# A change to a kernel

A Trainium2 kernel in Tile. Each change is traced through the code before it is run; then its result is given, and at the end why.

## The inputs

From the reference program:

~~~python
kernel_name = 'mk_xattn_ffn_d1_seqx_r4_08d96b'
~~~

The reference program's inputs, by name, type and shape:

~~~text
x: float32 [16, 256, 256]
ctx_1024: float32 [16, 256, 256]
L0_xattn_w_q: float32 [256, 256]
L0_xattn_w_k: float32 [256, 256]
L0_xattn_w_v: float32 [256, 256]
L0_xattn_w_o: float32 [256, 256]
L0_ffn_q_node_w: float32 [15, 256]
L0_ffn_q_node_b: float32 [15]
L0_ffn_q_w1: float32 [16, 256, 64]
L0_ffn_q_b1: float32 [16, 64]
L0_ffn_q_w2: float32 [16, 64, 256]
L0_ffn_q_b2: float32 [16, 256]
L0_ffn_k_node_w: float32 [15, 256]
L0_ffn_k_node_b: float32 [15]
L0_ffn_k_w1: float32 [16, 256, 64]
L0_ffn_k_b1: float32 [16, 64]
L0_ffn_k_w2: float32 [16, 64, 256]
L0_ffn_k_b2: float32 [16, 256]
L0_ffn_v_node_w: float32 [15, 256]
L0_ffn_v_node_b: float32 [15]
L0_ffn_v_w1: float32 [16, 256, 64]
L0_ffn_v_b1: float32 [16, 64]
L0_ffn_v_w2: float32 [16, 64, 256]
L0_ffn_v_b2: float32 [16, 256]
~~~

## The kernel

This version passes the check below. Parts that the changes do not touch are left out, as marked.

~~~python
from contextlib import ExitStack
import concourse.bass as bass
import concourse.tile as tile
from concourse import mybir
from concourse.masks import make_identity
from concourse._compat import with_exitstack
FP = mybir.dt.float32
BF = mybir.dt.bfloat16
I32 = mybir.dt.int32
AF = mybir.ActivationFunctionType
ALU = mybir.AluOpType
AX = mybir.AxisListType
P = 128
NB, S, D = 16, 256, 256
T = NB * S
NH, DH = 16, 16
HR = 32
G = P // HR
HCH = NH // G
NF, NL, NN, HW = 3, 16, 15, 64
PB = 2
TP = PB * S
NP = NB // PB
NT = TP // P
DC = D // P
HC = NL * HW // P
NJ = T // P + NL // 2
NJ1 = NJ - NL // 2
EPS = 1e-5
MASKED = -1e30
@with_exitstack
def xattn_ffn(ctx: ExitStack, tc: tile.TileContext, x, ctxT, wq, wk, wv, wo,
              node_w, node_b, w1, b1, w2, b2, out):
    nc = tc.nc
    PS = bass.MemoryType.PSUM
    ET = mybir.EngineType
    const = ctx.enter_context(tc.tile_pool(name="const", bufs=1))
    xs = [nc.dram_tensor(f"xs_{f}", (NL * (P + T), D), FP, kind="Internal").ap() for f in range(NF)]
    ys = [nc.dram_tensor(f"ys_{f}", (NJ * P, D), FP, kind="Internal").ap() for f in range(NF)]
    xres = const.tile([P, T // P, D], FP, tag="xres", name="xres")
    ident = const.tile([P, P], FP, tag="ident", name="ident")
    make_identity(nc, ident)
    later = const.tile([P, S], FP, tag="later", name="later")
# ... lines 44 to 47 left out
    for e in range(2):
        for dst, n, row in ((own, DH, DH * e), (first, 1, DH * (1 - e))):
            t = const.tile([P, 1], FP, tag=f"rows{e}{n}", name=f"rows{e}{n}")
            with tc.tile_pool(name="setup", bufs=1) as pool:
                w = pool.tile([P, G, n], FP, tag=f"w{e}{n}", name=f"w{e}{n}")
# ... lines 53 to 58 left out
    for e in range(2):
        t = const.tile([P, 1], FP, tag=f"scaled{e}", name=f"scaled{e}")
        nc.vector.tensor_scalar(t, own[e], DH ** -0.5, None, ALU.mult)
        scaled.append(t)
    above = const.tile([P, P], BF, tag="above", name="above")
# ... lines 64 to 66 left out
    every = const.tile([P, P], BF, tag="every", name="every")
    nc.gpsimd.memset(every, 1.0)
    region = const.tile([P, NF, NL], FP, tag="region", name="region")
    nc.gpsimd.iota(region, pattern=[[0, NF], [P + T, NL]], base=P, channel_multiplier=0,
                   allow_small_or_imprecise_dtypes=True)
    number = []
    for e, (base, by) in enumerate(((0, 1), (2 * NJ - 1, -1), (0, 1))):
        t = const.tile([P, 1], FP, tag=f"number{e}", name=f"number{e}")
        nc.gpsimd.iota(t, pattern=[[0, 1]], base=base, channel_multiplier=by,
                       allow_small_or_imprecise_dtypes=True)
        number.append(t)
    nc.vector.tensor_scalar(number[0], number[0], 0.5, 0.25, ALU.mult, ALU.add)
    name_of = const.tile([P, 2, NL], FP, tag="name_of", name="name_of")
    nc.gpsimd.iota(name_of, pattern=[[0, 2], [1, NL]], base=0, channel_multiplier=0,
                   allow_small_or_imprecise_dtypes=True)
    leaves = const.tile([P, T // P, NF, NL], BF, tag="leaves", name="leaves")
    dest_i = const.tile([P, T // P, NF], I32, tag="dest_i", name="dest_i")
    ones = const.tile([P, NT * NF, 1], FP, tag="ones", name="ones")
    nc.gpsimd.memset(ones, 1.0)
    parts = const.tile([P, 2 * NT], FP, tag="parts", name="parts")
    nc.gpsimd.memset(parts, -1.0 / D)
    eps = const.tile([P, 2 * NT], FP, tag="eps", name="eps")
    nc.gpsimd.memset(eps, EPS)
    up = const.tile([P, NF, 2, NL], I32, tag="up", name="up")
    rounding = const.tile([P, NF, 2, NL], FP, tag="rounding", name="rounding")
    for k in range(2):
        nc.gpsimd.memset(rounding[:, :, k, :], float((k + 1) * P // 2 - 1))
    until = const.tile([P, NF, NL], FP, tag="until", name="until")
    follows = const.tile([P, NF, 2, NL], FP, tag="follows", name="follows")
    nc.gpsimd.memset(follows, 1.0)
    nc.gpsimd.memset(follows[:, :, :, 0:1], 0.0)
    past = const.tile([P, NF, 2, NL + 1], FP, tag="past", name="past")
    nc.gpsimd.memset(past[:, :, :, 0:1], 1.0)
    nb_sb = const.tile([P, 1], FP, tag="nb", name="nb_sb")
    nc.gpsimd.memset(nb_sb, 0.0)
    for e in range(2):
        nc.gpsimd.dma_start(out=nb_sb[HW * e:HW * e + NF * NN, :], in_=node_b.rearrange("o n -> n o"))
    leafw = ctx.enter_context(tc.tile_pool(name="leafw", bufs=2))
    AFTER = {"reuse_waits": "tile"}
    b1_sb = const.tile([P, NF, NL // 2, 2], FP, tag="b1", name="b1_sb")
    for h in range(2):
        for e in range(2):
            nc.gpsimd.dma_start(out=b1_sb[h * HW:(h + 1) * HW, :, :, e],
                                in_=b1[e * HW:(e + 1) * HW, :].rearrange("h (f c) -> h f c", f=NF))
    w1_sb, w2_sb = {}, {}
    def leaf_weights(f, pool, engine):
        w1_sb[f] = pool.tile([P, DC, NL * HW], FP, tag="w1", name=f"w1_{f}")
        engine.dma_start(out=w1_sb[f], in_=w1[f].rearrange("(c p) n -> p c n", p=P))
        w2_sb[f] = pool.tile([HW + 1, NL, D], FP, tag="w2", name=f"w2_{f}")
        engine.dma_start(out=w2_sb[f][0:HW], in_=w2[f].rearrange("(l h) n -> h l n", h=HW))
        engine.dma_start(out=w2_sb[f][HW:HW + 1], in_=b2[f:f + 1])
    nc.scalar.preload_act_table_set("natural_log_exp_and_others")
    late = ctx.enter_context(tc.tile_pool(name="late", bufs=2))
    def first_stage(stack):
        gone = stack.enter_context(tc.tile_pool(name="gone", bufs=2))
        one = stack.enter_context(tc.tile_pool(name="one", bufs=1))
        two = stack.enter_context(tc.tile_pool(name="two", bufs=2))
        three = stack.enter_context(tc.tile_pool(name="three", bufs=3))
        six = stack.enter_context(tc.tile_pool(name="six", bufs=6))
        ps = stack.enter_context(tc.tile_pool(name="ps_c", bufs=1, space=PS))
        banks = [[ps.tile([P, TP], FP, tag=f"b{i}{g}", name=f"bank{i}{g}") for g in range(G)] for i in range(2)]
        xts, cts = {}, {}
        def load_x(p):
            xts[p] = xres[:, p * NT:(p + 1) * NT, :]
            nc.sync.dma_start(out=xts[p], in_=x[p * TP:(p + 1) * TP, :].rearrange("(t p) d -> p t d", p=P))
        def load_ctx(p):
            cts[p] = gone.tile([P, DC, TP], FP, tag="ctx", name=f"ctx_{p}")
            nc.sync.dma_start(out=cts[p], in_=ctxT[:, p * TP:(p + 1) * TP].rearrange("(c p) t -> p c t", p=P))
        load_x(0)
        load_ctx(0)
        def weight(name, src):
            t = (one if name == "wo" else gone).tile([P, DC, src.shape[1]], FP, tag=name, bufs=1, name=name)
            nc.sync.dma_start(out=t, in_=src.rearrange("(c p) n -> p c n", p=P))
            return t
        wk_sb, wq_sb, wv_sb, wo_sb = (weight(n, w) for n, w in (("wk", wk), ("wq", wq), ("wv", wv), ("wo", wo)))
        nw_sb = one.tile([P, DC, HW], FP, tag="nw", name="nw")
# ... lines 143 to 145 left out
        for i in range(2):
            va = one.tile([P, NT, NH, HR], FP, tag=f"va{i}", name=f"va{i}")
# ... lines 148 to 150 left out
            mx = one.tile([P, 2, G, HR], FP, tag=f"mx{i}", name=f"mx{i}")
# ... lines 152 to 154 left out
        def bank():
            used[0] += 1
            return spots[0][(used[0] - 1) % len(spots[0])]
        qTs, kTs, aTs, xns, xnTs, gos, ways, sofar = {}, {}, {}, {}, {}, {}, {}, {}
        sums = one.tile([P, 2 * NT], FP, tag="sums", name="sums")
        negm = one.tile([P, 2 * NT], FP, tag="negm", name="negm")
        squares = one.tile([P, 2 * NT], FP, tag="squares", name="squares")
        def add_up(p, tiles):
            for t in tiles:
                junk = two.tile([P, D], BF, tag="junka", name=f"junks_{p}_{t}")
                nc.scalar.activation(junk, xts[p][:, t, :], AF.Identity, accum_out=sums[:, t:t + 1])
        def means(a, b):
            nc.vector.tensor_tensor(negm[:, a:b], sums[:, a:b], parts[:, a:b], ALU.mult)
        def spread(k, p, tiles):
            for t in tiles:
                junk = two.tile([P, D], BF, tag="junka", name=f"junkq_{k}_{p}_{t}")
                nc.scalar.activation(junk, xts[p][:, t, :], AF.Square, bias=negm[:, 4 * k + t:4 * k + t + 1],
                                     accum_out=squares[:, 4 * k + t:4 * k + t + 1])
        scales, logs = {}, {}
        def roots(a, b, name):
            n = b - a
            ve = three.tile([P, 2 * NT], FP, tag="ve", name=f"ve{name}")[:, 0:n]
            nc.vector.scalar_tensor_tensor(ve, squares[:, a:b], 1.0 / D, eps[:, a:b], ALU.mult, ALU.add)
            ln = three.tile([P, 2 * NT], FP, tag="ln", name=f"ln{name}")[:, 0:n]
            nc.scalar.activation(ln, ve, AF.Ln)
            y = three.tile([P, 2 * NT], FP, tag="y0", name=f"y0{name}")[:, 0:n]
            nc.scalar.activation(y, ln, AF.Exp, scale=-0.5)
            logs[0] = ve, y
        def rstd(a, b, name):
            ve, y = logs[0]
            t = three.tile([P, 2 * NT], FP, tag="yt", name=f"yt{name}")[:, 0:b - a]
            nc.vector.tensor_tensor(t, ve, y, ALU.mult)
            nc.vector.scalar_tensor_tensor(t, t, -0.5, y, ALU.mult, ALU.mult)
            rs = two.tile([P, 2 * NT], FP, tag="rs", name=f"rs{name}")
            nc.vector.scalar_tensor_tensor(rs[:, a:b], t, 1.5, y, ALU.add, ALU.mult)
            nm = two.tile([P, 2 * NT], FP, tag="nm", name=f"nm{name}")
            nc.vector.tensor_tensor(nm[:, a:b], negm[:, a:b], rs[:, a:b], ALU.mult)
            scales[0] = rs, nm
        def normalise(k, p, tiles, engine=nc.gpsimd):
            kind = "ab"[k]
            if tiles[0] == 0:
                pool = late if k else gone
                xns[kind, p] = pool.tile([P, NT, D], FP, tag="xn" + kind, bufs=1 + k, name=f"xn{kind}{p}")
            rs, nm = scales[0]
            for t in tiles:
                i = 4 * k + t
                engine.tensor_scalar(xns[kind, p][:, t, :], xts[p][:, t, :], rs[:, i:i + 1], nm[:, i:i + 1],
                                        ALU.mult, ALU.add)
        def turn(kind, p, h):
            if h == 0:
                xnTs[kind, p] = (one if kind == "b" else gone).tile([P, DC, TP], FP, tag="xnT" + kind, bufs=1,
                                                                    name=f"xnT{kind}_{p}")
            pt = bank().rearrange("p (c t) -> p c t", c=DC)
            for c in range(DC):
                for t in range(2):
                    nc.tensor.transpose(pt[:, c, t * P:(t + 1) * P], xns[kind, p][:, 2 * h + t, c * P:(c + 1) * P], ident)
            nc.scalar.copy(xnTs[kind, p][:, :, h * S:(h + 1) * S], pt)
        def project(p, m, w, src, dst, scale, bias):
            pk = bank()
            for d in range(DC):
                nc.tensor.matmul(pk, w[:, d, m * P:(m + 1) * P], src[:, d, :], start=(d == 0), stop=(d == DC - 1))
            for e in range(2):
                nc.scalar.activation(dst[:, 2 * m + e, :], pk, AF.Identity, scale=scale[e], bias=bias[e])
        def queries(p, m):
            if m == 0:
                qTs[p] = gone.tile([P, HCH, TP], FP, tag="xqT", name=f"xqT_{p}")
            project(p, m, wq_sb, xnTs["a", p], qTs[p], scaled, (0.0, 0.0))
        def keys(p, m):
            if m == 0:
                kTs[p] = two.tile([P, HCH, TP], FP, tag="xkT", name=f"xkT_{p}")
                aTs[p] = two.tile([P, DC, TP], FP, tag="aT", name=f"aT_{p}")
            project(p, m, wk_sb, cts[p], kTs[p], own, first)
        def values(p, h):
            pv = bank()
            for t in range(2):
                for d in range(DC):
                    at = (2 * h + t) * P
                    nc.tensor.matmul(pv[:, t * D:(t + 1) * D], cts[p][:, d, at:at + P], wv_sb[:, d, :],
                                     start=(d == 0), stop=(d == DC - 1))
            nc.scalar.copy(vas[p % 2][:, 2 * h:2 * h + 2, :, 0:DH], pv.rearrange("p (t h d) -> p t h d", t=2, d=DH))
        def residual(p, h):
            po = bank()
            for t in range(2):
                for d in range(DC):
                    at = (2 * h + t) * P
                    nc.tensor.matmul(po[:, t * D:(t + 1) * D], aTs[p][:, d, at:at + P], wo_sb[:, d, :],
                                     start=(d == 0), stop=(d == DC - 1))
            for t in range(2):
                xt = xts[p][:, 2 * h + t, :]
                nc.vector.tensor_tensor_reduce(xt, po[:, t * D:(t + 1) * D], xt, 1.0, 0.0, ALU.add, ALU.add,
                                               sums[:, NT + 2 * h + t:NT + 2 * h + t + 1])
        turned_nodes, backs = {}, {}
        def nodes(p, a=0, n=NT):
            w = n // 2 * P
            pn = bank()[:, 0:w]
            for d in range(DC):
                for e in range(2):
                    at = a * P + e * w
                    nc.tensor.matmul(pn[HW * e:HW * e + HW], nw_sb[:, d, :], xnTs["b", p][:, d, at:at + w],
                                     start=(d == 0), stop=(d == DC - 1), skip_group_check=True)
            tn = one.tile([P, D], FP, tag="tn", name=f"tn_{p}_{a}")
            nc.scalar.activation(tn[:, 0:w], pn, AF.Identity, bias=nb_sb)
            turned_nodes[p, a] = tn
        def back(p, a=0, n=NT):
            tn = turned_nodes.pop((p, a))
            pt = bank()[:, 0:n * HW].rearrange("p (j r) -> p j r", r=P)
            for j in range(n // 2):
                nc.tensor.transpose(pt[:, j, :], tn[:, j * P:(j + 1) * P], ident)
            gos[p, a] = two.tile([P, NT, NF * NN], FP, tag="go", name=f"go_{p}_{a}")[:, 0:n]
            for e in range(2):
                nc.vector.tensor_scalar(gos[p, a][:, e * n // 2:(e + 1) * n // 2], pt[:, :, HW * e:HW * e + NF * NN], 0.0, None, ALU.is_ge)
        def route(p, levels, a=0, n=NT):
            t0 = p * NT + a
            go = gos[p, a].rearrange("p t (f n) -> p (t f) n", f=NF)
            for k in levels:
                if k == 8:
                    nxt = leaves[:, t0:t0 + n].rearrange("p t f (k e) -> p (t f) k e", e=2)
                else:
                    nxt = two.tile([P, NT * NF, k, 2], FP, tag=f"w{2 * k}", name=f"way{2 * k}_{p}_{a}")[:, 0:n * NF]
                way = ways.pop((p, a)) if k > 1 else ones[:, 0:n * NF]
                nc.vector.tensor_tensor(nxt[:, :, :, 1], way, go[:, :, k - 1:2 * k - 1], ALU.mult)
                nc.vector.tensor_tensor(nxt[:, :, :, 0], way, nxt[:, :, :, 1], ALU.subtract)
                ways[p, a] = nxt.rearrange("p t n e -> p t (n e)")
        def add_leaves(p, a=0, n=NT):
            t0 = p * NT + a
            for t in range(t0, t0 + n + (t0 + n == T // P - 2)):
                sofar[t] = six.tile([P, NF * NL], BF, tag="sofar", name=f"sofar_{t}")
                if t == 0:
                    nc.gpsimd.memset(sofar[t], 0.0)
                else:
                    nc.gpsimd.tensor_tensor(sofar[t], sofar[t - 1],
                                            leaves[:, t - 1].rearrange("p f l -> p (f l)"), ALU.add)
        rows = []
        ranks = {}
        def tile_leaves(t):
            return leaves[:, t].rearrange("p f l -> p (f l)")
        def totals():
            t = T // P - 2
            bank_of_totals = bank()
            for i, b in enumerate((sofar[t], tile_leaves(t), tile_leaves(t + 1))):
                nc.tensor.matmul(bank_of_totals[:, 0:NF * NL], every, b, start=(i == 0), stop=(i == 2))
            sums_of = bank_of_totals[:, 0:NF * NL].rearrange("p (f l) -> p f l", f=NF)
            nc.vector.tensor_tensor(up, sums_of.unsqueeze(2).to_broadcast([P, NF, 2, NL]), rounding, ALU.add)
            sums_left.append(sums_of)
        sums_left = []
        def ends():
            nc.vector.tensor_tensor(until, sums_left[0], region, ALU.add)
        def counts(p, a=0, n=NT):
            t0 = p * NT + a
            pc = bank()[:, 0:n * NF * NL].rearrange("p (t l) -> p t l", t=n)
            for t in range(n):
                nc.tensor.matmul(pc[:, t, :], above, leaves[:, t0 + t].rearrange("p f l -> p (f l)"),
                                 start=True, stop=False)
                before = [sofar[t0 + t]] if t0 + t in sofar else [sofar[t0 + t - 1], tile_leaves(t0 + t - 1)]
                for i, b in enumerate(before):
                    nc.tensor.matmul(pc[:, t, :], every, b, start=False, stop=(i == len(before) - 1))
            rk = two.tile([P, NT, NF * NL], FP, tag="rk", name=f"rk_{t0}")[:, 0:n]
            nc.vector.tensor_tensor(rk, pc, region.rearrange("p f l -> p (f l)").unsqueeze(1)
# ... lines 313 to 316 left out
        def places(p, a=0, n=NT):
            t0 = p * NT + a
            nc.vector.tensor_reduce(dest_i[:, t0:t0 + n].rearrange("p t f -> p (t f)"), ranks.pop((p, a)), AX.X, ALU.max)
            rows.extend((f, t0 + t, xns["b", p][:, a + t, :]) for f in range(NF) for t in range(n))
            rows.sort(key=lambda r: r[0] if r[1] >= (NP - 2) * NT else -1)
        scatters, ending = {f: [] for f in range(NF)}, [False]
        zero = one.tile([P, D], FP, tag="tn", name="zero")
        nc.gpsimd.memset(zero, 0.0)
        def zeros():
            for f in range(NF):
                z = nc.gpsimd.dma_start(out=xs[f].rearrange("(l r) d -> r l d", l=NL)[0:P],
                                        in_=zero.unsqueeze(1).to_broadcast([P, NL, D]))
                tc.add_to_no_dep_group(f"xs_{f}", z.ins)
                scatters[f].append(z)
        def send(n):
            if ending[0]:
                n = min(n, sum(f == 0 or t < (NP - 2) * NT for f, t, _ in rows))
            for f, t, row in rows[:n]:
                s = nc.gpsimd.indirect_dma_start(
                    out=xs[f], out_offset=bass.IndirectOffsetOnAxis(ap=dest_i[:, t, f:f + 1], axis=0),
                    in_=row, in_offset=None)
                if scatters[f]:
                    tc.declare_no_dep(s.ins, group=f"xs_{f}", reason="each token has a row of its own")
                tc.add_to_no_dep_group(f"xs_{f}", s.ins)
                scatters[f].append(s)
            del rows[:n]
        at2, probabilities = {}, {}
        def maxima(bk, p, b, c):
            q, k = qTs[p][:, c, b * S:(b + 1) * S], kTs[p][:, c, b * S:(b + 1) * S]
            for qt in range(2):
                for g in range(G):
                    r = slice(HR * g, HR * g + HR)
                    nc.tensor.matmul(bk[g][:, qt * P:(2 * qt + 1) * P], q[r, qt * P:(qt + 1) * P],
                                     k[r, 0:(qt + 1) * P], start=True, stop=True)
            h = DH * (1 - c % 2)
            for g in range(G):
                for qt in range(2):
                    n = (qt + 1) * P
                    junk = two.tile([P, S], BF, tag="junk", name=f"junk_{p}_{b}_{c}_{qt}_{g}")
                    nc.vector.tensor_tensor_reduce(junk[:, 0:n], bk[g][:, qt * P:qt * P + n], later[:, S - n:], -1.0,
                                                   -MASKED, ALU.add, ALU.min, mxs[c % 2][:, qt, g, h:h + 1])
        def turn_max(bk, p, b, c):
            pm = bk[2][:, 0:S]
            for qt in range(2):
                nc.tensor.transpose(pm[:, qt * P:(qt + 1) * P], mxs[c % 2][:, qt].rearrange("p h r -> p (h r)"), ident)
            q = qTs[p][:, c, b * S:(b + 1) * S]
            nc.vector.tensor_tensor(q, pm, q, ALU.add)
        def probs(bk, p, b, c):
            q, k = qTs[p][:, c, b * S:(b + 1) * S], kTs[p][:, c, b * S:(b + 1) * S]
            for kt in range(2):
                for g in range(G):
                    r = slice(HR * g, HR * g + HR)
                    nc.tensor.matmul(bk[g][:, 0:3 * P].rearrange("p (k n) -> p k n", n=P)[:, kt:3 - kt:2 - kt, :],
                                     k[r, kt * P:(kt + 1) * P], q[r, kt * P:], start=True, stop=True)
            pT = two.tile([P, G, 3, P], FP, tag="pT", name=f"pT_{p}_{b}_{c}")
            pf = pT.rearrange("p g k n -> p g (k n)")
            for g in range(G):
                nc.scalar.activation(pf[:, g, :], bk[g][:, 0:3 * P], AF.Exp)
            probabilities[p, b, c] = pT
        def causal(p, b, c):
            pf = probabilities[p, b, c].rearrange("p g k n -> p g (k n)")
            nc.gpsimd.affine_select(out=pf[:, :, 0:S], in_=pf[:, :, 0:S], compare_op=ALU.is_ge, fill=0.0, base=0,
                                    pattern=[[0, G], [0, 2], [1, P]], channel_multiplier=-1)
        def weighted(bk, p, b, c):
            pT = probabilities.pop((p, b, c))
            av = bk[0][:, 0:S]
            for kt in range(2):
                for g in range(G):
                    r = slice(HR * g, HR * g + HR)
                    nc.tensor.matmul(av[r, kt * P:], vas[p % 2][:, 2 * b + kt, 8 * (c // 2) + 2 * g + c % 2, :],
                                     pT[:, g, kt:3 - kt:2 - kt, :],
                                     start=(kt == 0), stop=(kt == 1), skip_group_check=True)
            tv = two.tile([P, S // HR, HR], FP, tag="tv", name=f"tv_{p}_{b}_{c}")
            nc.vector.transpose(tv.rearrange("p n r -> p (n r)"), av)
            rd = three.tile([P, S // HR], FP, tag="rd", name=f"rd_{p}_{b}_{c}")
            nc.vector.reciprocal(rd, tv[:, :, DH])
            m, e = divmod(c, 2)
            if e == 0:
                at2[b, m] = two.tile([P, S // HR, 2, DH], FP, tag="at2", name=f"at2_{p}_{b}_{m}")
# ... lines 396 to 398 left out
        def turned_back(p, b, c):
            m, e = divmod(c, 2)
            if e == 1:
                nc.vector.transpose(aTs[p][:, m, b * S:(b + 1) * S], at2[b, m].rearrange("p n e d -> p (n e d)"))
        STEPS = PB * HCH
        last = NP - 1
        def beside(p, s):
            nxt, far, prev, old = p + 1, p + 2, p - 1, p - 2
            plan = {i: ([], [], []) for i in range(STEPS)}
            def put(i, where, f, *args):
                plan[i][where].append(lambda: f(*args))
            def norm(i, k, q, tiles, name):
                a, b = 4 * k + tiles[0], 4 * k + tiles[-1] + 1
                put(i, 2, means, a, b)
                put(i, 2, spread, k, q, tiles)
                put(i, 2, roots, a, b, name)
                put(i, 2, rstd, a, b, name)
                put(i, 2, normalise, k, q, tiles)
            if p == last:
# ... lines 418 to 443 left out
                put(7, 2, rstd, NT, NT + 2, "half0")
                return plan[s]
            for i in range(2):
                put(3 * i, 0, queries, nxt, i)
# ... lines 448 to 450 left out
            if far < NP:
                put(0, 2, load_ctx, far)
                at = 3 if p else 4
                put(at, 1, turn, "a", far, 0)
                put(at + 1, 1, turn, "a", far, 1)
# ... lines 456 to 466 left out
            if ahead + 1 < NP:
                put(4, 2, load_x, ahead + 1)
            start, end = 0 if ahead < NP else NT, 2 * NT if prev >= 0 else NT
            if start < end:
                at = 3 if p else 4
                plan[at][0].insert(0, lambda: roots(start, end, f"{p}"))
                put(at + 1, 0, rstd, start, end, f"{p}")
# ... lines 474 to 490 left out
            if old >= 0:
# ... lines 492 to 495 left out
                put(3, 2, places, old)
            return plan[s]
        LATER = {2: lambda: leaf_weights(0, leafw, nc.gpsimd), 12: lambda: leaf_weights(1, leafw, nc.gpsimd), 6: zeros}
        for f in (load_x, load_ctx):
# ... lines 500 to 516 left out
        groups = [(p, b, c) for p in range(NP) for b in range(PB) for c in range(HCH)]
        n = len(groups)
        for i in range(n):
            now, before = banks[i % 2], banks[1 - i % 2]
            spots[0], used[0] = [now[1], now[3], now[0]], 0
            lists = beside(*divmod(i, STEPS))
            maxima(now, *groups[i])
            if i > 0:
                probs(before, *groups[i - 1])
                causal(*groups[i - 1])
                if i % STEPS < 4 or i >= n - 2 * STEPS:
                    send(1)
            ending[0] = i == n - 1
# ... lines 530 to 541 left out
        now, before = banks[n % 2], banks[1 - n % 2]
        dot = one.tile([1, 1], FP, tag="dot", name="dot")
        def send_apart(n):
            for _ in range(n):
                send(1)
                nc.gpsimd.memset(dot, 0.0)
# ... lines 548 to 573 left out
        places(*half0)
        send_apart(len(rows))
        nodes(*half1)
        back(*half1)
# ... lines 578 to 582 left out
        def finish():
            send(len(rows))
            ending[0] = False
            return scatters, lambda: send(1), [xns["b", p] for p in range(NP - 2, NP)]
        return finish
    def tables(pool, psum, fs):
        n = len(fs)
        fs = slice(fs[0], fs[-1] + 1)
        shape = [P, n, 2, NL]
        flat = lambda t: t.rearrange("p f k l -> p (f k l)")
        tag = f"{fs.start}"
        new = lambda name, shape: pool.tile(shape, FP, tag=name + tag, name=name + tag)
        H = P // 2
# ... lines 596 to 599 left out
        before = past[:, fs]
        nc.vector.tensor_scalar(before[:, :, 0, 1:], end[:, :, 0, :], number[0], None, ALU.is_le)
        nc.vector.tensor_tensor(end[:, :, 1, :], end[:, :, 1, :], end[:, :, 0, :], ALU.subtract)
        nc.vector.tensor_scalar(before[:, :, 1, 1:], end[:, :, 1, :], number[1], None, ALU.is_le)
        mine = new("mine", shape)
        nc.vector.tensor_tensor(mine, before[:, :, :, 0:NL], before[:, :, :, 1:], ALU.subtract)
        base = new("base", [P, n, NL])
        nc.vector.tensor_tensor(base, cnt[:, :, 0, :], cnt[:, :, 1, :], ALU.add)
        nc.vector.scalar_tensor_tensor(base, base, -float(H), until[:, fs], ALU.mult, ALU.add)
        shift = new("shift", [P, n, NL])
        nc.vector.tensor_tensor(shift, end[:, :, 0, :], cnt[:, :, 0, :], ALU.subtract)
        nc.vector.scalar_tensor_tensor(shift, shift, float(P), base, ALU.mult, ALU.subtract)
        begin = new("begin", shape)
        nc.vector.scalar_tensor_tensor(begin[:, :, 0, :], number[2].to_broadcast([P, n * NL])
                                       .rearrange("p (f l) -> p f l", f=n), float(H), shift, ALU.mult, ALU.subtract)
        nc.vector.scalar_tensor_tensor(begin[:, :, 1, :], cnt[:, :, 0, :], float(P), base, ALU.mult, ALU.add)
        tab = new("tab", [P, 2, n])
        for f in range(n):
            own = pool.tile([P, 2, 2, NL], FP, tag="own_tab", name=f"own_tab{fs.start + f}")
            for i, of in enumerate((name_of, begin[:, f])):
                nc.vector.tensor_tensor_reduce(own[:, i], of, mine[:, f], 1.0, 0.0, ALU.mult, ALU.add,
                                               tab[:, i, f:f + 1])
        yield
        for f in range(n):
            pr = psum.tile([1, 2, 2 * NJ], FP, tag="r", bufs=1, name=f"prow_{fs.start + f}")
            for i in range(2):
                nc.tensor.matmul(pr[:, i, :], tab[:, i, f:f + 1], ident[:, 0:2 * NJ], start=True, stop=True)
            row = pool.tile([1, 2, 2 * NJ], I32, tag=f"row{fs.start + f}", name=f"row{fs.start + f}")
            nc.vector.tensor_copy(row, pr)
            yield row, shift[:, f], begin[:, f, 1], (end[:, f, 1], cnt[:, f])
    def second_stage(stack, last_pool, scatters, send_one, rest):
        leaf_weights(2, last_pool, nc.sync)
        one = stack.enter_context(tc.tile_pool(name="f_one", bufs=1, **AFTER))
        three = stack.enter_context(tc.tile_pool(name="f_three", bufs=3, **AFTER))
        six = stack.enter_context(tc.tile_pool(name="f_six", bufs=6, **AFTER))
        ten = stack.enter_context(tc.tile_pool(name="f_ten", bufs=10, **AFTER))
        ps = stack.enter_context(tc.tile_pool(name="ps_f", bufs=2, space=PS, **AFTER))
        NBUF = 4
        ws1_all = one.tile([P, NBUF, DC, P], FP, tag="ws1", name="ws1")
        hT_all = one.tile([HW + 1, NBUF, P], FP, tag="hT", name="hT")
        nc.gpsimd.memset(ws1_all[:, :, :, HW:], 0.0)
        nc.gpsimd.memset(hT_all[HW:], 1.0)
        ws1 = [ws1_all[:, i] for i in range(NBUF)]
        hT = [hT_all[:, i] for i in range(NBUF)]
        table = [t for t in tables(one, ps, (0,)) if t]
        others = tables(one, ps, (1, 2))
        next(others)
        spot_i = const.tile([P, NF, T // P], I32, tag="spot_i", name="spot_i")
        spot_of.append(spot_i)
        def spots(f):
            wide = [P, T // P, NL]
            _, shift, limit, (end, cnt) = table[f]
            of = lambda t: t.unsqueeze(1).to_broadcast(wide)
            own = one.tile(wide, FP, tag="own", name=f"own_{f}")
            spot = one.tile([P, T // P], FP, tag="spot", name=f"spot_{f}")
            more = one.tile([P, NL], FP, tag="more", name=f"more_{f}")
            nc.vector.tensor_tensor(more, cnt[:, 1], cnt[:, 0], ALU.subtract)
            nc.vector.tensor_tensor(more, more, end, ALU.subtract)
            yield nc.vector.tensor_scalar(more, more, float(P // 2), float(P // 2 * (2 * NJ - 1)), ALU.mult, ALU.add)
            nc.vector.tensor_tensor(more, more, limit, ALU.subtract)
            yield nc.vector.tensor_tensor(more, more, shift, ALU.subtract)
            yield nc.vector.tensor_tensor(own, dest_i[:, :, f].unsqueeze(2).to_broadcast(wide), of(limit), ALU.is_ge)
            yield nc.vector.tensor_tensor(own, own, of(more), ALU.mult)
            yield nc.vector.tensor_tensor(own, own, of(shift), ALU.add)
            yield nc.vector.tensor_tensor(own, own, leaves[:, :, f, :], ALU.mult)
            yield nc.vector.tensor_reduce(spot, own, AX.X, ALU.add)
            at = one.tile([P, NF, 2, NL], I32, tag="at", name=f"at_{f}").rearrange("p f k l -> p (f k l)")
            at = at[:, 0:2 * T // P].rearrange("p (k t) -> p k t", k=2)
            yield nc.vector.tensor_tensor(at[:, 0], spot, dest_i[:, :, f], ALU.add)
            yield nc.vector.tensor_scalar(at[:, 1], at[:, 0], 7, 1, ALU.logical_shift_right, ALU.bitwise_and)
            yield nc.vector.tensor_scalar(spot_i[:, f, :], at[:, 0], 8, 8, ALU.logical_shift_right, ALU.logical_shift_left)
            yield nc.vector.tensor_scalar(at[:, 0], at[:, 0], P - 1, 1, ALU.bitwise_and, ALU.logical_shift_left)
            nc.vector.tensor_tensor(at[:, 0], at[:, 0], at[:, 1], ALU.add)
            yield nc.vector.tensor_tensor(spot_i[:, f, :], spot_i[:, f, :], at[:, 0], ALU.add)
        why = "worked out on chip from counts, and clamped"
        order = [j for k in range(NJ - NJ1) for j in (4 * k, 4 * k + 1, 4 * k + 2, 4 * k + 3, NJ1 + k)]
        work = [(f, j) for f in range(NF) for j in order]
        xTs, ys_ps = {}, {}
        def halves(j):
            return range(2 if j >= NJ1 else 1)
        at = {}
        def fetch(i):
            f, j = work[i]
            xt = ten.tile([P, D], FP, tag="xt", name=f"xt_{f}_{j}")
            n = P // len(halves(j))
            if j not in at:
                at.clear()
                n_at = 2 if j >= NJ1 else 4 - j % 4 if i else 1
                part = slice(2 * j, 2 * j + 2) if j >= NJ1 else slice(2 * j, 2 * j + 2 * n_at, 2)
                at[j] = nc.values_load_multi_w_load_instructions(
                    table[f][0][0:1, 1, part], engines=[ET.SP], min_val=0,
                    max_val=NL * (P + T) - P, skip_runtime_bounds_check_because=why)[1]
                if j < NJ1:
                    at.update({j + k: at[j][k:k + 1] for k in range(n_at)})
            for e in halves(j):
                ld = nc.sync.dma_start(out=xt[e * n:(e + 1) * n], in_=xs[f][bass.ds(at[j][e], n), :])
                for s in scatters[f]:
                    tc.add_manual_dep(ld.ins, s.ins.name, mybir.DependencyInfo(
                        mybir.DependencyClass.Sync, mybir.DependencyReason.DATA), reason="any token may be read")
            return xt
        leaf_of, second, stores = {}, {}, []
        tick = one.tile([1, 1], FP, tag="tick", name="tick")
        def leaf(i, e, engine):
            f, j = work[i]
            return nc.values_load(table[f][0][0:1, 0, 2 * j + e:2 * j + e + 1], engines=[engine], min_val=0, max_val=NL - 1,
                                  skip_runtime_bounds_check_because=why)
        def staged(i):
            f, j = work[i]
            w = w1_sb[f].rearrange("p c (l h) -> p c l h", h=HW)
            for e in halves(j):
                l = leaf(i, e, ET.DVE)
                nc.vector.tensor_copy(ws1[i % NBUF][:, :, e * HW:(e + 1) * HW],
                                      w[:, :, bass.ds(l, 1), :].rearrange("p c l h -> p c (l h)"))
            leaf_of[i] = leaf(i, 0, ET.PE)
            if j >= NJ1:
                second[i] = one.tile([HW + 1, D], FP, tag="second", name=f"second_{i}")
                nc.vector.tensor_copy(second[i], w2_sb[f][:, bass.ds(l, 1), :].rearrange("h l d -> h (l d)"))
        def turn(i, xt):
            if i % 2 == 0:
                xTs[i // 2] = ps.tile([P, 2, DC, P], FP, tag="x", name=f"px_{i}")
            pt = xTs[i // 2]
            for c in range(DC):
                nc.tensor.transpose(pt[:, i % 2, c, :], xt[:, c * P:(c + 1) * P], ident)
            if i % 2 or i == len(work) - 1:
                n = i % 2 + 1
                xT = three.tile([P, 2, DC, P], FP, tag="xT", name=f"xT_{i}")
                nc.scalar.copy(xT[:, 0:n], pt[:, 0:n])
                xTs[i // 2] = xT
        def layer1(i):
            ph = ps.tile([P, P], FP, tag="h", name=f"ph_{i}")
            w = ws1[i % NBUF]
            for c in range(DC):
                nc.tensor.matmul(ph, w[:, c, :], xTs[i // 2][:, i % 2, c, :], start=(c == 0), stop=(c == DC - 1))
            f, j = work[i]
            n = P // len(halves(j))
            b = b1_sb[:, f].rearrange("h c e -> h (c e)")
            for e in halves(j):
                r = slice(e * HW, (e + 1) * HW)
                nc.scalar.activation(hT[i % NBUF][0:HW, e * n:(e + 1) * n], ph[r, e * n:(e + 1) * n], AF.Relu,
                                     bias=b[r, bass.ds(leaf(i, e, ET.Activation), 1)])
        def layer2(i):
            f, j = work[i]
            k = j % 2 if j < NJ1 else 0
            if k == 0:
                ys_ps[0] = ps.tile([P, 2, D], FP, tag="y", name=f"py_{f}_{j}")
            py = ys_ps[0]
            n = P // len(halves(j))
            l = leaf_of.pop(i)
            for e in halves(j):
                nc.tensor.matmul(py[e * n:(e + 1) * n, k, :], hT[i % NBUF][:, e * n:(e + 1) * n],
                                 second[i] if e else w2_sb[f][:, bass.ds(l, 1), :].rearrange("h l d -> h (l d)"),
                                 start=True, stop=True, skip_group_check=(n < P))
            if k or j >= NJ1:
                n = k + 1
                y = six.tile([P, 2, D], FP, tag="y", name=f"y_{f}_{j}")
                nc.vector.tensor_copy(y[:, 0:n], py[:, 0:n])
                m = j // 2 * 2 * P
                to = ys[f][m:m + 2 * P, :].rearrange("(p t) d -> p t d", t=2)
                if j < NJ1:
                    stores.append(lambda: nc.scalar.dma_start(out=to, in_=y))
                else:
                    nc.sync.dma_start(out=to[:, j % 2:j % 2 + 1], in_=y[:, 0:n])
        SPOTS, placing = {20: 0, NJ + 12: 1, NJ + 24: 2}, [iter(())]
        AHEAD = 9
        fetched = {i: fetch(i) for i in range(AHEAD)}
        for i in range(len(work) + 4):
            if i + AHEAD < len(work):
                fetched[i + AHEAD] = fetch(i + AHEAD)
            if i == 2:
                table.extend(others)
            if i in SPOTS:
                placing[0] = spots(SPOTS[i])
            next(placing[0], None)
            if i < len(work):
                staged(i)
                turn(i, fetched.pop(i))
            if 0 <= i - 2 < len(work):
                layer1(i - 2)
            while stores:
                stores.pop(0)()
            if 0 <= i - 3 < len(work):
                layer2(i - 3)
            f, j = divmod(i, NJ)
            if f == 0 and i % 2 == 0 and 4 <= i or 0 < f < NF and j % 5 in (1, 3, 4) and (j > 5 or f == 2):
                nc.gpsimd.tensor_copy(tick, hT[(i - 2) % NBUF][0:1, 0:1])
                if f == 0:
                    send_one()
                else:
                    next(rest)
    def gathers(pool, sent):
        for f in range(2):
            old = [w1_sb[f].rearrange("p c (t d) -> p (c t) d", d=D)] + (sent if f else [])
            old = [t[:, i] for t in old for i in range(t.shape[1])]
            room = 2 * NB - len(old)
            for t in range(2 * NB):
                got[f, t] = gather(pool.tile([P, D], FP, tag=f"g{f}", bufs=room, name=f"g_{f}_{t}") if t < room
                                   else old[t - room], f, t)
                yield
    def gather(g, f, t):
        nc.gpsimd.indirect_dma_start(
            out=g, out_offset=None, in_=ys[f],
            in_offset=bass.IndirectOffsetOnAxis(ap=spot_of[0][:, f, t:t + 1], axis=0))
        return g
    def third_stage(stack, pool, rest):
        two = stack.enter_context(tc.tile_pool(name="a_two", bufs=2, **AFTER))
        three = stack.enter_context(tc.tile_pool(name="a_three", bufs=3, **AFTER))
        ps = stack.enter_context(tc.tile_pool(name="ps_a", bufs=2, space=PS, **AFTER))
        def v(t):
            if t < n:
                got[2, t] = gather(pool.tile([P, D], FP, tag="g2", bufs=6, name=f"g_2_{t}"), 2, t)
        def turn(b, f):
            pt = ps.tile([P, DC, S], FP, tag="t", name=f"pt_{f}_{b}")
            for i in range(2):
                g = got.pop((f, 2 * b + i))
                for c in range(DC):
                    nc.tensor.transpose(pt[:, c, i * P:(i + 1) * P], g[:, c * P:(c + 1) * P], ident)
            tT = two.tile([P, DC, S], FP, tag=f"T{f}", name=f"T_{f}_{b}")
            (nc.scalar.copy if f else nc.vector.tensor_copy)(tT, pt)
            return tT
        def probs(b, qt, qT, kT):
            pz = ps.tile([P, S], FP, tag="z", name=f"pz_{b}_{qt}")
            for d in range(DC):
                nc.tensor.matmul(pz, qT[:, d, qt * P:(qt + 1) * P], kT[:, d, :],
                                 start=(d == 0), stop=(d == DC - 1))
            mx = three.tile([P, 1], FP, tag="fmx", name=f"fmx_{b}_{qt}")
            nc.vector.tensor_reduce(mx, pz, AX.X, ALU.max)
            nc.vector.tensor_scalar(mx, mx, -D ** -0.5, None, ALU.mult)
            pr = three.tile([P, S], FP, tag="pr", name=f"pr_{b}_{qt}")
            den = three.tile([P, 1], FP, tag="den", name=f"den_{b}_{qt}")
            nc.scalar.activation(pr, pz, AF.Exp, bias=mx, scale=D ** -0.5, accum_out=den)
            rd = three.tile([P, 1], FP, tag="frd", name=f"frd_{b}_{qt}")
            nc.vector.reciprocal(rd, den)
            return pr, rd
        def turned(b, qt, pr):
            pt = ps.tile([P, 2, P], FP, tag="u", name=f"ptf_{b}_{qt}")
            for kt in range(2):
                nc.tensor.transpose(pt[:, kt, :], pr[:, kt * P:(kt + 1) * P], ident)
            pT = two.tile([P, 2, P], FP, tag="fpT", name=f"fpT_{b}_{qt}")
            nc.scalar.copy(pT, pt)
            return pT
        def result(b, qt, pT, rd, v):
            t = 2 * b + qt
            po = ps.tile([P, D], FP, tag="o", name=f"po3_{t}")
            for kt in range(2):
                nc.tensor.matmul(po, pT[:, kt, :], v[kt], start=(kt == 0), stop=(kt == 1))
            ot = three.tile([P, D], FP, tag="ot", name=f"ot_{t}")
            nc.vector.scalar_tensor_tensor(ot, po, rd, xres[:, t, :], ALU.mult, ALU.add)
            nc.sync.dma_start(out=out[t * P:(t + 1) * P, :], in_=ot)
# ... lines 848 to 851 left out
        for i in range(n + 2):
            b, qt = divmod(i, 2)
            v(i + 2)
            if i % 4 < 3:
# ... lines 856 to 860 left out
            if 0 < i <= n:
                pTs[i - 1] = turned(*divmod(i - 1, 2), made[i - 1][0])
            if i > 1:
                b, qt = divmod(i - 2, 2)
                if qt == 0:
                    vs[b] = [got.pop((2, 2 * b + kt)) for kt in range(2)]
                result(b, qt, pTs.pop(i - 2), made.pop(i - 2)[1], vs[b])
    spot_of, got = [], {}
    with ExitStack() as stack:
        with tc.manual_schedule(engines={ET.PE, ET.DVE, ET.Activation, ET.Pool}):
            finish = first_stage(stack)
        scatters, send_one, sent = finish()
    last_pool = ctx.enter_context(tc.tile_pool(name="leafw2", bufs=1, **AFTER))
    pool = ctx.enter_context(tc.tile_pool(name="gather", bufs=2, **AFTER))
    rest = gathers(pool, sent)
    with ExitStack() as stack:
        with tc.manual_schedule(engines={ET.PE, ET.DVE, ET.Pool, ET.SP, ET.Activation}):
            second_stage(stack, last_pool, scatters, send_one, rest)
    with tc.manual_schedule(engines={ET.PE, ET.Pool}):
        third_stage(ctx, pool, rest)
def kernel(**inputs):
# ... lines 882 to 884 left out
    def laid(a):
        return np.ascontiguousarray(np.asarray(a))
    f = [{n: np.asarray(inputs[f"L0_ffn_{k}_{n}"]) for n in
          ("node_w", "node_b", "w1", "b1", "w2", "b2")} for k in "qkv"]
    arrays = {
# ... lines 890 to 896 left out
        "node_b": laid(np.concatenate([w["node_b"] for w in f])[None]),
        "w1": laid(np.stack([w["w1"].transpose(1, 0, 2).reshape(D, NL * HW) for w in f])),
        "b1": laid(np.stack([w["b1"].reshape(HC, P) for w in f]).reshape(NF * HC, P).T),
        "w2": laid(np.stack([w["w2"].reshape(NL * HW, D) for w in f])),
        "b2": laid(np.stack([w["b2"] for w in f])),
    }
    nc = bacc.Bacc("TRN2", target_bir_lowering=False, num_devices=1)
    args = [nc.dram_tensor(f"in_{n}", a.shape, mybir.dt.from_np(a.dtype), kind="ExternalInput").ap()
            for n, a in arrays.items()]
    args.append(nc.dram_tensor("out", (T, D), FP, kind="ExternalOutput").ap())
    with tile.TileContext(nc) as tc:
        xattn_ffn(tc, *args)
    r = run_bass_kernel_spmd(nc, [{f"in_{n}": a for n, a in arrays.items()}], core_ids=[0])
    return np.asarray(r.results[0]["out"]).reshape(NB, S, D)
~~~

## The check

Each version is built for the chip and then run in the instruction-level simulator with its race detector on. The run must end, and the outputs must be finite and agree with the reference within bounds. A version can fail by a data race, a semaphore race, a deadlock, NaN or inf, wrong values, a read of memory that it has not written, or a refusal by the build. The simulator fills memory that was never written with NaN and refuses most reads of bytes that still belong to an earlier tile. Tile gives a tile its slot at its first write; tiles of one tag take their slots in the order in which the code first writes them, while other ready work may be reordered; a deadlock over slots is found when the kernel is built. The race detector takes semaphore waits and drains, with what follows from them, as order. Queue order serves between TensorE's matmuls and transposes, except in the row-tile case below; on another engine it does not order a compute instruction's write after an earlier compute instruction's read, whatever the distance. It also counts as data races, when nothing orders them, two engines on one PSUM bank and 32-partition quadrant, reads included; two matmuls from different row tiles of one tiling mode into one bank and quadrant; and two Pool instructions in which different Q7 cores both read or both write the same 16 partitions, the cores being counted from each operand's start partition. A wait on an engine's compute instruction covers its earlier compute instructions. Most reads of SBUF or PSUM bytes last written under another tensor's name are refused, padding included.

## Change 1, to the kernel above

~~~diff
--- before.py
+++ after.py
@@ -637,7 +637,6 @@
         NBUF = 4
         ws1_all = one.tile([P, NBUF, DC, P], FP, tag="ws1", name="ws1")
         hT_all = one.tile([HW + 1, NBUF, P], FP, tag="hT", name="hT")
-        nc.gpsimd.memset(ws1_all[:, :, :, HW:], 0.0)
         nc.gpsimd.memset(hT_all[HW:], 1.0)
         ws1 = [ws1_all[:, i] for i in range(NBUF)]
         hT = [hT_all[:, i] for i in range(NBUF)]
@@ -675,6 +674,11 @@
         order = [j for k in range(NJ - NJ1) for j in (4 * k, 4 * k + 1, 4 * k + 2, 4 * k + 3, NJ1 + k)]
         work = [(f, j) for f in range(NF) for j in order]
         xTs, ys_ps = {}, {}
+        def unit(i):
+            g, k = divmod(i, 5)
+            return 3 * g + k // 2
+        def second_of(i):
+            return work[i][1] < NJ1 and i % 5 % 2
         def halves(j):
             return range(2 if j >= NJ1 else 1)
         at = {}
@@ -708,7 +712,8 @@
             w = w1_sb[f].rearrange("p c (l h) -> p c l h", h=HW)
             for e in halves(j):
                 l = leaf(i, e, ET.DVE)
-                nc.vector.tensor_copy(ws1[i % NBUF][:, :, e * HW:(e + 1) * HW],
+                side = e or second_of(i)
+                nc.vector.tensor_copy(ws1[unit(i) % NBUF][:, :, side * HW:(side + 1) * HW],
                                       w[:, :, bass.ds(l, 1), :].rearrange("p c l h -> p c (l h)"))
             leaf_of[i] = leaf(i, 0, ET.PE)
             if j >= NJ1:
@@ -726,17 +731,26 @@
                 nc.scalar.copy(xT[:, 0:n], pt[:, 0:n])
                 xTs[i // 2] = xT
         def layer1(i):
+            f, j = work[i]
+            if j < NJ1 and not second_of(i):
+                return
             ph = ps.tile([P, P], FP, tag="h", name=f"ph_{i}")
-            w = ws1[i % NBUF]
-            for c in range(DC):
-                nc.tensor.matmul(ph, w[:, c, :], xTs[i // 2][:, i % 2, c, :], start=(c == 0), stop=(c == DC - 1))
-            f, j = work[i]
-            n = P // len(halves(j))
+            w = ws1[unit(i) % NBUF]
             b = b1_sb[:, f].rearrange("h c e -> h (c e)")
-            for e in halves(j):
+            if j < NJ1:
+                for c in range(DC):
+                    for e in range(2):
+                        r, t = slice(e * HW, (e + 1) * HW), i - 1 + e
+                        nc.tensor.matmul(ph[r], w[:, c, r], xTs[t // 2][:, t % 2, c, :], start=(c == 0),
+                                         stop=(c == DC - 1), skip_group_check=True)
+            else:
+                for c in range(DC):
+                    nc.tensor.matmul(ph, w[:, c, :], xTs[i // 2][:, i % 2, c, :], start=(c == 0), stop=(c == DC - 1))
+            for e in range(2):
                 r = slice(e * HW, (e + 1) * HW)
-                nc.scalar.activation(hT[i % NBUF][0:HW, e * n:(e + 1) * n], ph[r, e * n:(e + 1) * n], AF.Relu,
-                                     bias=b[r, bass.ds(leaf(i, e, ET.Activation), 1)])
+                t, cols, l = (i - 1 + e, slice(0, P), 0) if j < NJ1 else (i, r, e)
+                nc.scalar.activation(hT[t % NBUF][0:HW, cols], ph[r, cols], AF.Relu,
+                                     bias=b[r, bass.ds(leaf(t, l, ET.Activation), 1)])
         def layer2(i):
             f, j = work[i]
             k = j % 2 if j < NJ1 else 0
@@ -762,7 +776,7 @@
         SPOTS, placing = {20: 0, NJ + 12: 1, NJ + 24: 2}, [iter(())]
         AHEAD = 9
         fetched = {i: fetch(i) for i in range(AHEAD)}
-        for i in range(len(work) + 4):
+        for i in range(len(work) + 5):
             if i + AHEAD < len(work):
                 fetched[i + AHEAD] = fetch(i + AHEAD)
             if i == 2:
@@ -777,8 +791,8 @@
                 layer1(i - 2)
             while stores:
                 stores.pop(0)()
-            if 0 <= i - 3 < len(work):
-                layer2(i - 3)
+            if 0 <= i - 4 < len(work):
+                layer2(i - 4)
             f, j = divmod(i, NJ)
             if f == 0 and i % 2 == 0 and 4 <= i or 0 < f < NF and j % 5 in (1, 3, 4) and (j > 5 or f == 2):
                 nc.gpsimd.tensor_copy(tick, hT[(i - 2) % NBUF][0:1, 0:1])
~~~

### Trace

1. The hunks in order.
 - Setup: drops `nc.gpsimd.memset(ws1_all[:, :, :, HW:], 0.0)`, the only whole-tile initialisation of columns 64..127 of the four `ws1` buffers.
 - Adds `unit(i)` and `second_of(i)`, pure index helpers over `work`.
 - `staged`: the destination becomes `ws1[unit(i) % NBUF]`, half `side`.
 - `layer1`: the first tile of a pair returns early. The second tile does two 64-column matmul sets into `ph[0:64]` and `ph[64:128]` (tag `h`) and writes two `hT` buffers. Half tiles keep the 128-column form.
 - Loop bound: `len(work) + 4` becomes `+ 5`.
 - `layer2` lags by 4 instead of 3, which touches `hT`, `second`, `leaf_of`, tag `y` and the `ys` stores.
 - The final context line, the `tick` copy from `hT[(i - 2) % NBUF]`, is unchanged.

2. Index arithmetic. T = 4096, so NJ = 32 + 8 = 40 and NJ1 = 32. `order` repeats four full tiles and one half tile: i = 0..4 gives j = 0, 1, 2, 3, 32, and i = 5..9 gives 4, 5, 6, 7, 33. `work` has 120 entries, and 40 is a multiple of 5, so i % 5 keeps its meaning for every f. `unit` gives 0,0,1,1,2 for i = 0..4, 3,3,4,4,5 for 5..9, and 71 for i = 119. `second_of` is 1 for i % 5 of 1 and 3. It is 0 for 0 and 2 and False for 4, where `False * HW` is 0 and the slice is legal.

3. Does any matmul read a `ws1` column that the dropped memset used to fill? For unit 0, `staged(0)` writes columns 0..63 and `staged(1)` writes 64..127; `layer1(1)` runs at trip 3 and reads both. For unit 2, `staged(4)` writes both halves through `for e in halves(j)` before `layer1(4)` at trip 6. Every other unit repeats one of these two shapes, so all bytes are written under the name `ws1` before the first read.

4. Reuse of `ws1`. Unit 4 (i = 7, 8) takes slot 0, written from trip 7, after `layer1(1)` was issued at trip 3. The Tile-tracked wait points backwards in program order, so there is no cycle.

5. The paired matmuls. `w[:, c, r]` is K = 128, M = 64, moving N = 128, with output on partitions 0..63 or 64..127. Could `start` of e = 1 at c = 0 clear the bits of e = 0? The Trainium skill's PSUM page puts the clear on the bank times the quadrants written, and the two outputs occupy disjoint quadrants. The row tile is the full 128 in both cases, so the row-tile collision rule does not apply.

6. `xTs` for a pair that spans two tiles. `layer1(6)` at trip 8 uses t = 5 (`xTs[2]`, copied at trip 5) and t = 6 (`xTs[3]`, copied at trip 7). `layer1(8)` at trip 10 uses t = 7 and t = 8 (`xTs[4]`, copied at trip 9). Tag `xT` has three slots: `xT_11` takes `xT_5`'s slot at trip 11, after that tile's last read at trip 8. `xT_7`, last read at trip 10, is replaced at trip 13. Both hold.

7. The activations. For a pair, e = 1 reads `ph[64:128, 0:128]` with bias `b[64:128]` and writes `hT[...][0:64]`. `b1_sb` holds the same rows in both partition halves (`for h in range(2)`), and leaf t has the same f as i. For a half tile, `cols = r` equals the former `e * n:(e + 1) * n`, with leaf index e. The values are right.

8. `hT`, `second` and stores under the longer lag. `layer2(t)` runs at trip t + 4, while `hT[t]` is written at trip t + 3 (first of a pair) or t + 2. Its slot is next written for t + 4 at trip t + 6 or later. `second` (one buffer) is written at trip 4, read by `layer2(4)` at trip 8, and rewritten at trip 9. `layer2(119)` runs at trip 123 and stores directly; the pair of `layer2(118)` is queued at trip 122 and popped at 123. The bound 125 covers them. `ys[0]` is complete in the trace at trip 43, and the first gather comes at trip 46 (f = 1, j = 6), after the stores. One more PE leaf value is live at a time; no printed line gives a register limit.

9. The remaining reader of `hT` is the unchanged pacing line:
 `nc.gpsimd.tensor_copy(tick, hT[(i - 2) % NBUF][0:1, 0:1])`,
 guarded for f = 0 by `i % 2 == 0 and 4 <= i`. In the old code `layer1(i - 2)` had just written that element in the same trip. Does it still? At trip 4, i - 2 = 2, so the copy reads `hT[2][0:1, 0:1]`, partition 0, column 0 of buffer 2.

10. Writers of that byte up to trip 4.
 - `nc.gpsimd.memset(hT_all[HW:], 1.0)` writes partition 64 only.
 - Trip 2 calls `layer1(0)`: j = 0 < 32 and `second_of(0)` is 0, so it returns.
 - Trip 3 calls `layer1(1)`, which writes `hT[0]` and `hT[1]`.
 - Trip 4 calls `layer1(2)`: j = 2 and `second_of(2)` is 2 % 5 % 2 = 0, so it returns.
 - `hT[2]` rows 0..63 are first written by `layer1(3)`, issued at trip 5.
 So the Pool copy at trip 4 reads an element that nothing has written under the name `hT`.

11. Could the later Activation write come first? The copy is traced before `layer1(3)`, so Tile records that write as one that must follow the read. No line makes the read wait for it. Apart from the memset of partition 64, the only `hT` writes before it in the trace are in buffers 0 and 1. The operand therefore holds either never-written bytes or bytes left by an earlier tile, since `f_one` opens after the first stage's pools closed.

12. Later ticks: trip 6 reads `hT[0]` (i - 2 = 4, written by `layer1(4)` that trip), which is defined. Trip 8 reads slot 2 after `layer1(3)` and `layer1(6)`, also defined. The fault is confined to trip 4, which every build contains. `tick` feeds no output, so wrong values would not follow from it; the illegal read itself is what is met.

13. Weighing. The pair regrouping, bank use, slot reuse and loop tail hold up. The one fault found is the trip-4 read of `hT[2][0:1, 0:1]`, which occurs on every schedule, because the read precedes the first write in trace order. The forecast is a refusal for a read of unwritten or foreign bytes. Should the bytes be fresh NaN, the same read might be reported as NaN instead, which is less likely.

Verdict before the run: it reads memory that it has not written, or goes out of bounds (chance of passing: 4 in 100).

### Result

The version read memory that it had not written, or went out of bounds.

~~~text
RuntimeError: Attempt to read data for sbuf tensor hT_5400 (id: 1118) accessed memory that's potentially conflicting with
  - xkT_7_4293 (line 224, id: 910)
~~~

## Trying a fix

Steps 9 to 11 found it: `hT_5400` (id 1118) is the pacing copy's operand, and `xkT_7_4293` (line 224, id 910) is the first-stage key tile that held those bytes. The copy needs an already written buffer; `i - 3` gives one at every tick.

~~~diff
--- before.py
+++ after.py
@@ -796,5 +796,5 @@
             f, j = divmod(i, NJ)
             if f == 0 and i % 2 == 0 and 4 <= i or 0 < f < NF and j % 5 in (1, 3, 4) and (j > 5 or f == 2):
-                nc.gpsimd.tensor_copy(tick, hT[(i - 2) % NBUF][0:1, 0:1])
+                nc.gpsimd.tensor_copy(tick, hT[(i - 3) % NBUF][0:1, 0:1])
                 if f == 0:
                     send_one()
~~~

At trip 4 the copy now reads `hT[1]`, written by `layer1(1)` at trip 3. In general tile `i - 3` is written by trip `i`, even as the first of a pair, so Tile has a producer to wait for. The count of sends and gathers stays the same. The risk left is a fault that the early stop hid, in the paired matmuls or the longer `layer2` lag; the index arithmetic there holds. Chance of passing: 88 in 100.

The patched version passed the check.

The run confirms the cure: the refused read is gone and the build, the race checks and the outputs pass; the patched version was not run on a chip. The copy still waits for a `layer1` result, so the pacing stays, and the whole regrouping is kept. What it gives up is closeness: the tick now follows tile `i - 3`, written in the same trip or the one before. No other printed line needs the same mend.

## Why change 1 failed

The rule is the check's own: most reads of SBUF or PSUM bytes last written under another tensor's name are refused, and this copy's was. Before the change, `layer1(i - 2)` had written the element in the same trip, ahead of the copy.

By the code, `tick` has no printed reader, so on a chip the copy at trip 4 would carry a stray value nowhere and only loosen the pacing of that trip's `send_one()`; not run.

The trace in hindsight. The forecast was right, and steps 9 to 11 decided it. The result settles step 11's choice between unwritten bytes and an earlier tile's in favour of the latter, and ends step 13's alternative of a NaN report. The patched version keeps the pair regrouping, the `ws1` slots, the two-quadrant matmuls and the lag of 4, so what steps 3 to 8 conclude about them met no fault in the simulator. The register count left open in step 8 caused no refusal there.

To carry over. When a producer in a software-pipelined loop is skipped or delayed on some trips, recheck every other reader of its buffer by trip number, pacing copies with a fixed lag included, starting at the first trip.
